# A change to a kernel

A Trainium2 kernel in raw Bass. Each change is traced through the code before it is run; then its result is given, and at the end why.

## The kernel

This version passes the check below.

~~~python
from contextlib import ExitStack
import concourse.bass as bass
from concourse import mybir
F32 = mybir.dt.float32
I32 = mybir.dt.int32
ALU = mybir.AluOpType
ACT = mybir.ActivationFunctionType
P = 128
QUAD = 32
QUADS = P // QUAD
def build_tower(nc, ids, dense_ctx_t, tables, W1, b1, W2, b2, W3, out):
    batch, FEATS = ids.shape
    D = tables[0].shape[1]
    TILES = batch // P
    CTX = dense_ctx_t.shape[0]
    H1, H2 = W2.shape
    H1C, H2C = H1 // P, H2 // P
    COLS = FEATS - 1
    SLOTS = -(-COLS // QUADS)
    LAST_Q = COLS - QUADS * (SLOTS - 1)
    K_LAST = QUAD * LAST_Q + CTX
    BANKF = 4
    FGROUPS = [list(range(f, min(f + BANKF, FEATS))) for f in range(0, FEATS, BANKF)]
    NFG = len(FGROUPS)
    SG, GB, UB = QUADS, 4, 2
    UNITG = GB * UB
    UNITS = P // (SG * UNITG)
    with ExitStack() as ctx:
        def sb(name, shape, dt=F32):
            return ctx.enter_context(nc.sbuf_tensor(name, shape, dt))
        def pb(name, shape):
            return ctx.enter_context(nc.psum_tensor(name, shape, F32))
        def sem(name):
            return ctx.enter_context(nc.semaphore(name))
        ids_sb = sb("ids_sb", [P, TILES, FEATS], I32)
        emb = sb("emb", [P, FEATS, D])
        embT = sb("embT", [P, P, QUAD])
        pairs = sb("pairs", [P, TILES, SLOTS, P])
        w1_sb = sb("w1_sb", [P, SLOTS, H1])
        w2_sb = sb("w2_sb", [P, H1C, H2])
        w3_sb = sb("w3_sb", [P, H2C])
        b1_sb = sb("b1_sb", [P, H1C])
        b2_sb = sb("b2_sb", [P, H2C])
        h1T = sb("h1T", [P, H1C, P])
        h2T = sb("h2T", [P, H2C, P])
        y_sb = sb("y_sb", [P, TILES])
        ident = sb("ident", [P, P])
        tr_ps = pb("tr_ps", [P, 2, BANKF, P])
        gram_ps = pb("gram_ps", [P, 2, UNITG, P])
        mlp_a = pb("mlp_a", [P, 4, P])
        mlp_b = pb("mlp_b", [P, 4, P])
        ids_loaded = sem("ids_loaded")
        gathered = [sem(f"gathered{g}") for g in range(NFG)]
        zeroed = sem("zeroed")
        ident_zero = sem("ident_zero")
        ident_ready = sem("ident_ready")
        w1_loaded = sem("w1_loaded")
        ctx_loaded = sem("ctx_loaded")
        rest_loaded = sem("rest_loaded")
        transposed = sem("transposed")
        embT_by_dve = sem("embT_by_dve")
        embT_by_act = sem("embT_by_act")
        gram_done = sem("gram_done")
        pairs_by_dve = sem("pairs_by_dve")
        pairs_by_act = sem("pairs_by_act")
        h1_done = sem("h1_done")
        relu1_by_act = sem("relu1_by_act")
        relu1_by_dve = sem("relu1_by_dve")
        h2_done = sem("h2_done")
        relu2_done = sem("relu2_done")
        y_done = sem("y_done")
        y_copied = sem("y_copied")
        stored = sem("stored")
        DVE_FG = [g for g in range(NFG) if g % 2 == 0]
        ACT_FG = [g for g in range(NFG) if g % 2 == 1]
        NDVE, NACT = len(DVE_FG), len(ACT_FG)
        block = ctx.enter_context(nc.Block())
        @block.sync
        def _(sp):
            sp.dma_start(ids_sb[:, :, :], ids.rearrange("(p t) f -> p t f", t=TILES)).then_inc(ids_loaded, 16)
            sp.dma_start(b1_sb[:, :], b1).then_inc(rest_loaded, 16)
            sp.dma_start(b2_sb[:, :], b2).then_inc(rest_loaded, 16)
            sp.dma_start(w3_sb[:, :], W3).then_inc(rest_loaded, 16)
            sp.dma_start(w2_sb[:, :, :], W2.rearrange("(c k) n -> k c n", k=P)).then_inc(rest_loaded, 16)
            sp.wait_ge(zeroed, 1)
            row = 0
            for j in range(1, FEATS):
                a, q = divmod(j - 1, QUADS)
                sp.dma_start(w1_sb[QUAD * q:QUAD * q + j, a, :], W1[row:row + j, :]).then_inc(w1_loaded, 16)
                row += j
            sp.dma_start(w1_sb[QUAD * LAST_Q:K_LAST, SLOTS - 1, :], W1[row:row + CTX, :]).then_inc(w1_loaded, 16)
            sp.dma_start(pairs[QUAD * LAST_Q:K_LAST, :, SLOTS - 1, :], dense_ctx_t).then_inc(ctx_loaded, 16)
            sp.wait_ge(y_copied, 1)
            sp.dma_start(out.rearrange("(p t) o -> p (t o)", t=TILES), y_sb[:, :]).then_inc(stored, 16)
            sp.wait_ge(stored, 16)
        @block.gpsimd
        def _(pool):
            nc.gpsimd.memset(ident[:, :], 0.0).then_inc(ident_zero, 1)
            pool.wait_ge(ident_zero, 1)
            nc.gpsimd.affine_select(out=ident[:, :], in_=ident[:, :], compare_op=ALU.not_equal, fill=1.0,
                                    base=0, pattern=[[-1, P]], channel_multiplier=1).then_inc(ident_ready, 1)
            pool.wait_ge(ids_loaded, 16)
            for t in range(TILES):
                for g, group in enumerate(FGROUPS):
                    if t > 0:
                        pool.wait_ge(transposed, NFG * (t - 1) + g + 1)
                    for f in group:
                        pool.indirect_dma_start(emb[:, f, :], None, tables[f],
                                                bass.IndirectOffsetOnAxis(ids_sb[:, t, f:f + 1], 0),
                                                ).then_inc(gathered[g], 16)
        @block.tensor
        def _(pe):
            pe.wait_ge(ident_ready, 1)
            with pe.Fori(0, TILES) as t:
                for g, group in enumerate(FGROUPS):
                    pe.wait_ge(gathered[g], t * (16 * len(group)) + 16 * len(group))
                    if g >= 2:
                        if g % 2 == 0:
                            pe.wait_ge(embT_by_dve, t * NDVE + g // 2)
                        else:
                            pe.wait_ge(embT_by_act, t * NACT + g // 2)
                    for k, f in enumerate(group):
                        last = nc.tensor.transpose(tr_ps[:, g % 2, k, :], emb[:, f, :], ident[:, :])
                    last.then_inc(transposed, 1)
                pe.wait_ge(embT_by_dve, t * NDVE + NDVE)
                pe.wait_ge(embT_by_act, t * NACT + NACT)
                for u in range(UNITS):
                    if u >= 2:
                        pe.wait_ge(pairs_by_dve, t * UNITS + (u - 1))
                        pe.wait_ge(pairs_by_act, t * UNITS + (u - 1))
                    for g in range(UNITG):
                        p0 = SG * (UNITG * u + g)
                        last = nc.tensor.matmul(gram_ps[:, u % 2, g, 0:SG * COLS],
                                                embT[:, p0:p0 + SG, :],
                                                embT[:, p0:p0 + SG, 1:FEATS], start=True, stop=True)
                    last.then_inc(gram_done, 1)
                pe.wait_ge(pairs_by_dve, t * UNITS + UNITS)
                pe.wait_ge(pairs_by_act, t * UNITS + UNITS)
                pe.wait_ge(w1_loaded, 16 * (COLS + 1))
                pe.wait_ge(ctx_loaded, 16)
                for n in range(H1C):
                    bank = mlp_a if n < 2 else mlp_b
                    for a in range(SLOTS):
                        K = P if a < SLOTS - 1 else K_LAST
                        last = nc.tensor.matmul(bank[:, n % 2, :], w1_sb[0:K, a, P * n:P * (n + 1)],
                                                pairs[0:K, bass.ds(t, 1), a, :],
                                                start=(a == 0), stop=(a == SLOTS - 1))
                    if n % 2 == 1:
                        last.then_inc(h1_done, 1)
                pe.wait_ge(rest_loaded, 16 * 4)
                pe.wait_ge(relu1_by_act, t + 1)
                pe.wait_ge(relu1_by_dve, t + 1)
                for m in range(H2C):
                    for c in range(H1C):
                        last = nc.tensor.matmul(mlp_a[:, m, :], w2_sb[:, c, P * m:P * (m + 1)], h1T[:, c, :],
                                                start=(c == 0), stop=(c == H1C - 1))
                last.then_inc(h2_done, 1)
                pe.wait_ge(relu2_done, t + 1)
                for m in range(H2C):
                    last = nc.tensor.matmul(mlp_b[:, 2, bass.ds(t, 1)], h2T[:, m, :], w3_sb[:, m:m + 1],
                                            start=(m == 0), stop=(m == H2C - 1))
                last.then_inc(y_done, 1)
        def move_pairs(copy, u, s, t):
            for q in range(QUADS):
                slots = SLOTS if q < LAST_Q else SLOTS - 1
                src = gram_ps[QUAD * s:QUAD * (s + 1), u % 2, :, COLS * s + q:COLS * s + q + QUADS * (slots - 1) + 1:QUADS]
                p0 = SG * UNITG * u
                dst = pairs[QUAD * q:QUAD * (q + 1), bass.ds(t, 1), 0:slots, p0 + s:p0 + SG * UNITG:SG]
                last = copy(dst.rearrange("r o a g -> r (o g) a"), src)
            return last
        def move_embT(copy, g):
            group = FGROUPS[g]
            return copy(embT[:, :, group[0]:group[-1] + 1],
                        tr_ps[:, g % 2, 0:len(group), :].rearrange("d f p -> d p f"))
        @block.vector
        def _(dve):
            nc.vector.memset(w1_sb[:, :, :], 0.0).then_inc(zeroed, 1)
            nc.vector.memset(embT[:, :, FEATS:QUAD], 0.0)
            with dve.Fori(0, TILES) as t:
                for g in DVE_FG:
                    dve.wait_ge(transposed, t * NFG + (g + 1))
                    move_embT(nc.vector.tensor_copy, g).then_inc(embT_by_dve, 1)
                for u in range(UNITS):
                    dve.wait_ge(gram_done, t * UNITS + (u + 1))
                    for s in (0, 1):
                        last = move_pairs(nc.vector.tensor_copy, u, s, t)
                    last.then_inc(pairs_by_dve, 1)
                dve.wait_ge(h1_done, t * 2 + 2)
                for n in (2, 3):
                    last = nc.vector.tensor_scalar(h1T[:, n, :], mlp_b[:, n % 2, :], b1_sb[:, n:n + 1], 0.0,
                                                   ALU.add, ALU.max)
                last.then_inc(relu1_by_dve, 1)
            dve.wait_ge(y_done, TILES)
            nc.vector.tensor_copy(y_sb[:, :], mlp_b[:, 2, 0:TILES]).then_inc(y_copied, 1)
        @block.scalar
        def _(act):
            act.wait_ge(rest_loaded, 16 * 4)
            with act.Fori(0, TILES) as t:
                for g in ACT_FG:
                    act.wait_ge(transposed, t * NFG + (g + 1))
                    move_embT(nc.scalar.copy, g).then_inc(embT_by_act, 1)
                for u in range(UNITS):
                    act.wait_ge(gram_done, t * UNITS + (u + 1))
                    for s in (2, 3):
                        last = move_pairs(nc.scalar.copy, u, s, t)
                    last.then_inc(pairs_by_act, 1)
                act.wait_ge(h1_done, t * 2 + 1)
                for n in (0, 1):
                    last = nc.scalar.activation(h1T[:, n, :], mlp_a[:, n % 2, :], ACT.Relu, bias=b1_sb[:, n:n + 1])
                last.then_inc(relu1_by_act, 1)
                act.wait_ge(h2_done, t + 1)
                for m in range(H2C):
                    last = nc.scalar.activation(h2T[:, m, :], mlp_a[:, m, :], ACT.Relu, bias=b2_sb[:, m:m + 1])
                last.then_inc(relu2_done, 1)
def kernel(**inputs):
    import numpy as np
    import concourse.bacc as bacc
    from concourse.bass_utils import run_bass_kernel_spmd
    tiles = inputs["ids"].shape[0] // P
    ctx = inputs["dense_ctx"]
    feats = inputs["ids"].shape[1]
    laid = {
        "ids": inputs["ids"],
        "ctx_t": ctx.reshape(P, tiles, ctx.shape[1]).transpose(2, 1, 0),
        "W1": inputs["W_top1"],
        "b1": inputs["b_top1"].reshape(-1, P).T,
        "W2": inputs["W_top2"],
        "b2": inputs["b_top2"].reshape(-1, P).T,
        "W3": inputs["W_top3"].reshape(-1, P).T,
    }
    for f in range(feats):
        laid[f"tbl_{f}"] = inputs[f"tbl_{f}"]
    nc = bacc.Bacc("TRN2", target_bir_lowering=False, num_devices=1)
    arrays, aps = {}, {}
    for name, a in laid.items():
        a = np.ascontiguousarray(a)
        arrays[f"in_{name}"] = a
        aps[name] = nc.dram_tensor(f"in_{name}", a.shape, mybir.dt.from_np(a.dtype), kind="ExternalInput").ap()
    out = nc.dram_tensor("out_y", (inputs["ids"].shape[0], 1), F32, kind="ExternalOutput").ap()
    build_tower(nc, aps["ids"], aps["ctx_t"], [aps[f"tbl_{f}"] for f in range(feats)],
                aps["W1"], aps["b1"], aps["W2"], aps["b2"], aps["W3"], out)
    r = run_bass_kernel_spmd(nc, [arrays], core_ids=[0])
    return r.results[0]["out_y"]
~~~

## The check

Each version is built for the chip and then run in the instruction-level simulator with its race detector on. The run must end, and the outputs must be finite and agree with the reference within bounds. A version can fail by a data race, a semaphore race, a deadlock, NaN or inf, wrong values, a read of memory that it has not written, or a refusal by the build. The simulator fills memory that was never written with NaN and refuses most reads of bytes that still belong to an earlier tile.

## Change 1, to the kernel above

~~~diff
--- before.py
+++ after.py
@@ -2,29 +2,50 @@
 import concourse.bass as bass
 from concourse import mybir
 F32 = mybir.dt.float32
+F32R = mybir.dt.float32r
 I32 = mybir.dt.int32
 ALU = mybir.AluOpType
 ACT = mybir.ActivationFunctionType
 P = 128
 QUAD = 32
 QUADS = P // QUAD
-def build_tower(nc, ids, dense_ctx_t, tables, W1, b1, W2, b2, W3, out):
+LOOKED_UP = [4, 6, 7, 8, 11, 12, 15, 20, 21]
+ROWS_K = 125
+def runs(features):
+    out = []
+    for n, f in enumerate(features):
+        if out and out[-1][1] + out[-1][2] == f:
+            out[-1][2] += 1
+        else:
+            out.append([n, f, 1])
+    return out
+def build_tower(nc, ids, ids_by_feature, dense_ctx_t, tables, W1, b1, W2, b2, W3, out):
     batch, FEATS = ids.shape
     D = tables[0].shape[1]
     TILES = batch // P
     CTX = dense_ctx_t.shape[0]
     H1, H2 = W2.shape
     H1C, H2C = H1 // P, H2 // P
-    COLS = FEATS - 1
-    SLOTS = -(-COLS // QUADS)
-    LAST_Q = COLS - QUADS * (SLOTS - 1)
-    K_LAST = QUAD * LAST_Q + CTX
-    BANKF = 4
-    FGROUPS = [list(range(f, min(f + BANKF, FEATS))) for f in range(0, FEATS, BANKF)]
+    SLOTS = (FEATS - 1 + 1) // QUADS + 1
+    MOVED_SLOTS = 3
+    K_SLOTS = SLOTS - MOVED_SLOTS
+    first_j = QUADS * MOVED_SLOTS - 1
+    room = [[QUAD * q + first_j + q, QUAD * (q + 1)] for q in range(QUADS)]
+    placed = {}
+    for j, rows in sorted([(0, CTX)] + [(j, j) for j in range(1, first_j)], key=lambda x: -x[1]):
+        q = next(q for q in range(QUADS) if room[q][1] - room[q][0] >= rows)
+        placed[j] = room[q][0]
+        room[q][0] += rows
+    LATE = FEATS - QUADS
+    early = [f for f in range(LATE) if f not in LOOKED_UP]
+    FGROUPS = [early[n:n + 4] for n in range(0, len(early), 4)] + [list(range(LATE, FEATS))]
     NFG = len(FGROUPS)
-    SG, GB, UB = QUADS, 4, 2
-    UNITG = GB * UB
-    UNITS = P // (SG * UNITG)
+    NK = len(LOOKED_UP)
+    CH = tables[LOOKED_UP[0]].shape[0] // ROWS_K
+    SPRAY = 120
+    RING = 3
+    SG = QUADS
+    WHOLE, STAGE_A, STAGE_B = (1, FEATS, 8), (1, LATE, 8), (LATE, FEATS, 16)
     with ExitStack() as ctx:
         def sb(name, shape, dt=F32):
             return ctx.enter_context(nc.sbuf_tensor(name, shape, dt))
@@ -33,10 +54,17 @@
         def sem(name):
             return ctx.enter_context(nc.semaphore(name))
         ids_sb = sb("ids_sb", [P, TILES, FEATS], I32)
-        emb = sb("emb", [P, FEATS, D])
-        embT = sb("embT", [P, P, QUAD])
-        pairs = sb("pairs", [P, TILES, SLOTS, P])
-        w1_sb = sb("w1_sb", [P, SLOTS, H1])
+        emb = sb("emb", [P, TILES, sum(map(len, FGROUPS)), D])
+        embT = sb("embT", [P, TILES, P, QUAD])
+        table = sb("table", [P, RING, CH, D])
+        idrow = sb("idrow", [P, RING, batch], I32)
+        hi = sb("hi", [P, 2, CH, D], F32R)
+        lo = sb("lo", [P, 2, CH, D], F32R)
+        onehot = sb("onehot", [P, 2, CH, batch], F32R)
+        row_i = sb("row_i", [P, CH], I32)
+        row_f = sb("row_f", [P, CH])
+        pairs = sb("pairs", [P, 2, SLOTS, P])
+        w1_sb = sb("w1_sb", [P, K_SLOTS, H1])
         w2_sb = sb("w2_sb", [P, H1C, H2])
         w3_sb = sb("w3_sb", [P, H2C])
         b1_sb = sb("b1_sb", [P, H1C])
@@ -45,189 +73,354 @@
         h2T = sb("h2T", [P, H2C, P])
         y_sb = sb("y_sb", [P, TILES])
         ident = sb("ident", [P, P])
-        tr_ps = pb("tr_ps", [P, 2, BANKF, P])
-        gram_ps = pb("gram_ps", [P, 2, UNITG, P])
-        mlp_a = pb("mlp_a", [P, 4, P])
-        mlp_b = pb("mlp_b", [P, 4, P])
+        zero = sb("zero", [P, 1])
+        tr_ps = pb("tr_ps", [P, 2, 4, P])
+        gram_ps = pb("gram_ps", [P, 2, 2 * 4 * P])
+        acc = pb("acc", [P, 2, 4 * P])
         ids_loaded = sem("ids_loaded")
+        table_loaded = [sem(f"table_loaded{r}") for r in range(RING)]
         gathered = [sem(f"gathered{g}") for g in range(NFG)]
-        zeroed = sem("zeroed")
+        w1_zeroed = sem("w1_zeroed")
+        zero_ready = sem("zero_ready")
+        pads_zeroed = sem("pads_zeroed")
         ident_zero = sem("ident_zero")
         ident_ready = sem("ident_ready")
+        rows_ready = sem("rows_ready")
+        row_f_ready = sem("row_f_ready")
+        weights_loaded = sem("weights_loaded")
         w1_loaded = sem("w1_loaded")
-        ctx_loaded = sem("ctx_loaded")
-        rest_loaded = sem("rest_loaded")
+        onehot_ready = sem("onehot_ready")
+        hi_ready = sem("hi_ready")
+        lo_ready = sem("lo_ready")
+        looked_up = sem("looked_up")
+        vectors_out = sem("vectors_out")
         transposed = sem("transposed")
-        embT_by_dve = sem("embT_by_dve")
-        embT_by_act = sem("embT_by_act")
+        embT_by = [sem("embT_by_dve"), sem("embT_by_act")]
         gram_done = sem("gram_done")
         pairs_by_dve = sem("pairs_by_dve")
         pairs_by_act = sem("pairs_by_act")
+        rows_moved = sem("rows_moved")
         h1_done = sem("h1_done")
         relu1_by_act = sem("relu1_by_act")
         relu1_by_dve = sem("relu1_by_dve")
         h2_done = sem("h2_done")
-        relu2_done = sem("relu2_done")
+        relu2_by_act = sem("relu2_by_act")
+        relu2_by_dve = sem("relu2_by_dve")
         y_done = sem("y_done")
         y_copied = sem("y_copied")
         stored = sem("stored")
-        DVE_FG = [g for g in range(NFG) if g % 2 == 0]
-        ACT_FG = [g for g in range(NFG) if g % 2 == 1]
-        NDVE, NACT = len(DVE_FG), len(ACT_FG)
+        EARLY_TR = 2
+        STEPS = [("gram", 0, WHOLE)]
+        for t in range(1, TILES):
+            STEPS += [("transposes", t, g) for g in range(EARLY_TR)] + [("layers", t - 1, None)]
+            if t < TILES - 1:
+                STEPS += [("transposes", t, g) for g in range(EARLY_TR, NFG)] + [("gram", t, WHOLE)]
+            else:
+                STEPS += [("transposes", t, g) for g in range(EARLY_TR, NFG - 1)]
+                STEPS += [("gram", t, STAGE_A), ("h1_early", t, None), ("transposes", t, NFG - 1),
+                          ("gram", t, STAGE_B), ("layers", t, None)]
+        UNITS = {}
+        count, last_unit, moved_from = 0, {}, {}
+        for kind, t, stage in STEPS:
+            if kind == "gram":
+                UNITS[t, stage] = count
+                count += P // (SG * stage[2])
+                last_unit[t] = count
+                moved_from.setdefault(t, count)
+        MOVES = first_j
+        def tr_index(t, g):
+            return t * NFG + g
         block = ctx.enter_context(nc.Block())
         @block.sync
         def _(sp):
+            def load_table(k):
+                f, r = LOOKED_UP[k], k % RING
+                if k >= RING:
+                    sp.wait_ge(lo_ready, k - RING + 1)
+                src = tables[f].rearrange("(k c) d -> k c d", c=CH)
+                sp.dma_start(idrow[0:ROWS_K, r, :],
+                             ids_by_feature[f].partition_broadcast(ROWS_K)).then_inc(table_loaded[r], 16)
+                sp.dma_start(table[0:SPRAY, r, :, :], src[0:SPRAY, :, :]).then_inc(table_loaded[r], 16)
+                sp.dma_start(table[SPRAY:ROWS_K, r, :, :], src[SPRAY:, :, :]).then_inc(table_loaded[r], 16)
             sp.dma_start(ids_sb[:, :, :], ids.rearrange("(p t) f -> p t f", t=TILES)).then_inc(ids_loaded, 16)
-            sp.dma_start(b1_sb[:, :], b1).then_inc(rest_loaded, 16)
-            sp.dma_start(b2_sb[:, :], b2).then_inc(rest_loaded, 16)
-            sp.dma_start(w3_sb[:, :], W3).then_inc(rest_loaded, 16)
-            sp.dma_start(w2_sb[:, :, :], W2.rearrange("(c k) n -> k c n", k=P)).then_inc(rest_loaded, 16)
-            sp.wait_ge(zeroed, 1)
+            for k in range(RING):
+                load_table(k)
+            sp.dma_start(b1_sb[:, :], b1).then_inc(weights_loaded, 16)
+            sp.dma_start(b2_sb[:, :], b2).then_inc(weights_loaded, 16)
+            sp.dma_start(w3_sb[:, :], W3).then_inc(weights_loaded, 16)
+            for k in range(RING, RING + 2):
+                load_table(k)
+            sp.wait_ge(w1_zeroed, 1)
             row = 0
             for j in range(1, FEATS):
-                a, q = divmod(j - 1, QUADS)
-                sp.dma_start(w1_sb[QUAD * q:QUAD * q + j, a, :], W1[row:row + j, :]).then_inc(w1_loaded, 16)
+                a, q = divmod(j + 1, QUADS)
+                at = placed[j] if j in placed else QUAD * q
+                sp.dma_start(w1_sb[at:at + j, max(a - MOVED_SLOTS, 0), :], W1[row:row + j, :]).then_inc(w1_loaded, 16)
                 row += j
-            sp.dma_start(w1_sb[QUAD * LAST_Q:K_LAST, SLOTS - 1, :], W1[row:row + CTX, :]).then_inc(w1_loaded, 16)
-            sp.dma_start(pairs[QUAD * LAST_Q:K_LAST, :, SLOTS - 1, :], dense_ctx_t).then_inc(ctx_loaded, 16)
+            sp.dma_start(w1_sb[placed[0]:placed[0] + CTX, 0, :], W1[row:row + CTX, :]).then_inc(w1_loaded, 16)
+            for k in range(RING + 2, NK):
+                load_table(k)
+            sp.dma_start(w2_sb[:, :, :], W2.rearrange("(c k) n -> k c n", k=P)).then_inc(weights_loaded, 16)
+            for t in range(TILES):
+                sp.wait_ge(pairs_by_dve, moved_from[t])
+                sp.wait_ge(pairs_by_act, moved_from[t])
+                if t > 0:
+                    sp.wait_ge(rows_moved, 16 * MOVES * t)
+                for j in range(1, first_j):
+                    a, q = divmod(j + 1, QUADS)
+                    sp.dma_start(pairs[placed[j]:placed[j] + j, t % 2, MOVED_SLOTS, :],
+                                 pairs[QUAD * q:QUAD * q + j, t % 2, a, :]).then_inc(rows_moved, 16)
+                sp.dma_start(pairs[placed[0]:placed[0] + CTX, t % 2, MOVED_SLOTS, :],
+                             dense_ctx_t[:, t, :]).then_inc(rows_moved, 16)
             sp.wait_ge(y_copied, 1)
             sp.dma_start(out.rearrange("(p t) o -> p (t o)", t=TILES), y_sb[:, :]).then_inc(stored, 16)
             sp.wait_ge(stored, 16)
         @block.gpsimd
         def _(pool):
+            nc.gpsimd.iota(row_i[:, :], pattern=[[1, CH]], base=0, channel_multiplier=CH).then_inc(rows_ready, 1)
             nc.gpsimd.memset(ident[:, :], 0.0).then_inc(ident_zero, 1)
             pool.wait_ge(ident_zero, 1)
             nc.gpsimd.affine_select(out=ident[:, :], in_=ident[:, :], compare_op=ALU.not_equal, fill=1.0,
                                     base=0, pattern=[[-1, P]], channel_multiplier=1).then_inc(ident_ready, 1)
             pool.wait_ge(ids_loaded, 16)
             for t in range(TILES):
+                n = 0
                 for g, group in enumerate(FGROUPS):
                     if t > 0:
-                        pool.wait_ge(transposed, NFG * (t - 1) + g + 1)
+                        pool.wait_ge(gathered[g], 16 * len(group) * t)
                     for f in group:
-                        pool.indirect_dma_start(emb[:, f, :], None, tables[f],
+                        pool.indirect_dma_start(emb[:, t, n, :], None, tables[f],
                                                 bass.IndirectOffsetOnAxis(ids_sb[:, t, f:f + 1], 0),
                                                 ).then_inc(gathered[g], 16)
+                        n += 1
         @block.tensor
         def _(pe):
-            pe.wait_ge(ident_ready, 1)
-            with pe.Fori(0, TILES) as t:
-                for g, group in enumerate(FGROUPS):
-                    pe.wait_ge(gathered[g], t * (16 * len(group)) + 16 * len(group))
-                    if g >= 2:
-                        if g % 2 == 0:
-                            pe.wait_ge(embT_by_dve, t * NDVE + g // 2)
-                        else:
-                            pe.wait_ge(embT_by_act, t * NACT + g // 2)
-                    for k, f in enumerate(group):
-                        last = nc.tensor.transpose(tr_ps[:, g % 2, k, :], emb[:, f, :], ident[:, :])
-                    last.then_inc(transposed, 1)
-                pe.wait_ge(embT_by_dve, t * NDVE + NDVE)
-                pe.wait_ge(embT_by_act, t * NACT + NACT)
-                for u in range(UNITS):
+            def transposes(t, g):
+                n = tr_index(t, g)
+                pe.wait_ge(gathered[g], 16 * len(FGROUPS[g]) * (t + 1))
+                if n >= 2:
+                    pe.wait_ge(embT_by[n % 2], n // 2)
+                first = sum(map(len, FGROUPS[:g]))
+                for k in range(len(FGROUPS[g])):
+                    last = nc.tensor.transpose(tr_ps[:, n % 2, k, :], emb[:, t, first + k, :], ident[:, :])
+                last.then_inc(transposed, 1)
+            def look_up(k):
+                b = k % 2
+                pe.wait_ge(onehot_ready, k + 1)
+                pe.wait_ge(hi_ready, k + 1)
+                if k >= 2:
+                    pe.wait_ge(vectors_out, k - 1)
+                for part, tab in enumerate((hi, lo)):
+                    if part == 1:
+                        pe.wait_ge(lo_ready, k + 1)
+                    for c in range(CH):
+                        last = nc.tensor.matmul(acc[:, b, :], tab[0:ROWS_K, b, c, :], onehot[0:ROWS_K, b, c, :],
+                                                start=(part == 0 and c == 0), stop=(part == 1 and c == CH - 1))
+                last.then_inc(looked_up, 1)
+            def gram(t, stage):
+                lo_j, hi_j, per = stage
+                groups = tr_index(t, NFG if hi_j == FEATS else NFG - 1)
+                pe.wait_ge(embT_by[0], -(-groups // 2))
+                pe.wait_ge(embT_by[1], groups // 2)
+                width = SG * (hi_j - lo_j)
+                step = P if per == 8 else width
+                for n in range(P // (SG * per)):
+                    u = UNITS[t, stage] + n
                     if u >= 2:
-                        pe.wait_ge(pairs_by_dve, t * UNITS + (u - 1))
-                        pe.wait_ge(pairs_by_act, t * UNITS + (u - 1))
-                    for g in range(UNITG):
-                        p0 = SG * (UNITG * u + g)
-                        last = nc.tensor.matmul(gram_ps[:, u % 2, g, 0:SG * COLS],
-                                                embT[:, p0:p0 + SG, :],
-                                                embT[:, p0:p0 + SG, 1:FEATS], start=True, stop=True)
+                        pe.wait_ge(pairs_by_dve, u - 1)
+                        pe.wait_ge(pairs_by_act, u - 1)
+                    for g in range(per):
+                        p0 = SG * (per * n + g)
+                        last = nc.tensor.matmul(gram_ps[:, u % 2, step * g:step * g + width],
+                                                embT[:, t, p0:p0 + SG, :], embT[:, t, p0:p0 + SG, lo_j:hi_j],
+                                                start=True, stop=True)
                     last.then_inc(gram_done, 1)
-                pe.wait_ge(pairs_by_dve, t * UNITS + UNITS)
-                pe.wait_ge(pairs_by_act, t * UNITS + UNITS)
-                pe.wait_ge(w1_loaded, 16 * (COLS + 1))
-                pe.wait_ge(ctx_loaded, 16)
+            def h1_products(t, slots, opens, closes):
                 for n in range(H1C):
-                    bank = mlp_a if n < 2 else mlp_b
-                    for a in range(SLOTS):
-                        K = P if a < SLOTS - 1 else K_LAST
-                        last = nc.tensor.matmul(bank[:, n % 2, :], w1_sb[0:K, a, P * n:P * (n + 1)],
-                                                pairs[0:K, bass.ds(t, 1), a, :],
-                                                start=(a == 0), stop=(a == SLOTS - 1))
-                    if n % 2 == 1:
+                    for a in slots:
+                        last = nc.tensor.matmul(acc[:, n // 2, P * (n % 2):P * (n % 2 + 1)],
+                                                w1_sb[:, a - MOVED_SLOTS, P * n:P * (n + 1)],
+                                                pairs[:, t % 2, a, :],
+                                                start=(opens and n % 2 == 0 and a == slots[0]),
+                                                stop=(closes and a == slots[-1]), skip_group_check=True)
+                    if closes and n % 2 == 1:
                         last.then_inc(h1_done, 1)
-                pe.wait_ge(rest_loaded, 16 * 4)
+            def layers(t):
+                pe.wait_ge(pairs_by_dve, last_unit[t])
+                pe.wait_ge(pairs_by_act, last_unit[t])
+                if t < TILES - 1:
+                    pe.wait_ge(w1_loaded, 16 * FEATS)
+                    in_place = list(range(MOVED_SLOTS + 1, SLOTS))
+                    pe.wait_ge(rows_moved, 16 * MOVES * (t + 1))
+                    h1_products(t, in_place + [MOVED_SLOTS], True, True)
+                else:
+                    h1_products(t, [SLOTS - 1], False, True)
+                pe.wait_ge(weights_loaded, 16 * 4)
                 pe.wait_ge(relu1_by_act, t + 1)
                 pe.wait_ge(relu1_by_dve, t + 1)
                 for m in range(H2C):
                     for c in range(H1C):
-                        last = nc.tensor.matmul(mlp_a[:, m, :], w2_sb[:, c, P * m:P * (m + 1)], h1T[:, c, :],
+                        last = nc.tensor.matmul(acc[:, m, 2 * P:3 * P], w2_sb[:, c, P * m:P * (m + 1)], h1T[:, c, :],
                                                 start=(c == 0), stop=(c == H1C - 1))
-                last.then_inc(h2_done, 1)
-                pe.wait_ge(relu2_done, t + 1)
+                    last.then_inc(h2_done, 1)
+                pe.wait_ge(relu2_by_act, t + 1)
+                pe.wait_ge(relu2_by_dve, t + 1)
                 for m in range(H2C):
-                    last = nc.tensor.matmul(mlp_b[:, 2, bass.ds(t, 1)], h2T[:, m, :], w3_sb[:, m:m + 1],
+                    last = nc.tensor.matmul(acc[:, 1, 3 * P + t:3 * P + t + 1], h2T[:, m, :], w3_sb[:, m:m + 1],
                                             start=(m == 0), stop=(m == H2C - 1))
                 last.then_inc(y_done, 1)
-        def move_pairs(copy, u, s, t):
+            pe.wait_ge(ident_ready, 1)
+            for k in range(NK):
+                if k >= NK - NFG:
+                    transposes(0, k - (NK - NFG))
+                look_up(k)
+            pe.wait_ge(vectors_out, NK)
+            pe.wait_ge(pads_zeroed, 1)
+            for kind, t, arg in STEPS:
+                if kind == "transposes":
+                    transposes(t, arg)
+                elif kind == "gram":
+                    gram(t, arg)
+                elif kind == "layers":
+                    layers(t)
+                else:
+                    pe.wait_ge(pairs_by_dve, moved_from[t])
+                    pe.wait_ge(pairs_by_act, moved_from[t])
+                    pe.wait_ge(rows_moved, 16 * MOVES * (t + 1))
+                    h1_products(t, list(range(MOVED_SLOTS, SLOTS - 1)), True, False)
+        def move_pairs(copy, t, stage, n, s):
+            lo_j, hi_j, per = stage
+            u = UNITS[t, stage] + n
+            cols = hi_j - lo_j
+            step = P if per == 8 else SG * cols
+            view = gram_ps[QUAD * s:QUAD * (s + 1), u % 2, 0:step * per].rearrange("i (g c) -> i g c", g=per)
+            end = (hi_j - 1 + 1) // QUADS + 1
             for q in range(QUADS):
-                slots = SLOTS if q < LAST_Q else SLOTS - 1
-                src = gram_ps[QUAD * s:QUAD * (s + 1), u % 2, :, COLS * s + q:COLS * s + q + QUADS * (slots - 1) + 1:QUADS]
-                p0 = SG * UNITG * u
-                dst = pairs[QUAD * q:QUAD * (q + 1), bass.ds(t, 1), 0:slots, p0 + s:p0 + SG * UNITG:SG]
-                last = copy(dst.rearrange("r o a g -> r (o g) a"), src)
+                a = -(-(lo_j + 1 - q) // QUADS)
+                col = cols * s + QUADS * a + q - 1 - lo_j
+                src = view[:, :, col:col + QUADS * (end - 1 - a) + 1:QUADS]
+                p0 = SG * per * n
+                dst = pairs[QUAD * q:QUAD * (q + 1), t % 2, a:end, p0 + s:p0 + SG * per:SG]
+                last = copy(dst.rearrange("r a g -> r g a"), src)
             return last
-        def move_embT(copy, g):
-            group = FGROUPS[g]
-            return copy(embT[:, :, group[0]:group[-1] + 1],
-                        tr_ps[:, g % 2, 0:len(group), :].rearrange("d f p -> d p f"))
+        def move_vectors(copy, t, g):
+            for k, f, n in runs(FGROUPS[g]):
+                last = copy(embT[:, t, :, f:f + n],
+                            tr_ps[:, tr_index(t, g) % 2, k:k + n, :].rearrange("d f p -> d p f"))
+            return last
         @block.vector
         def _(dve):
-            nc.vector.memset(w1_sb[:, :, :], 0.0).then_inc(zeroed, 1)
-            nc.vector.memset(embT[:, :, FEATS:QUAD], 0.0)
-            with dve.Fori(0, TILES) as t:
-                for g in DVE_FG:
-                    dve.wait_ge(transposed, t * NFG + (g + 1))
-                    move_embT(nc.vector.tensor_copy, g).then_inc(embT_by_dve, 1)
-                for u in range(UNITS):
-                    dve.wait_ge(gram_done, t * UNITS + (u + 1))
-                    for s in (0, 1):
-                        last = move_pairs(nc.vector.tensor_copy, u, s, t)
-                    last.then_inc(pairs_by_dve, 1)
-                dve.wait_ge(h1_done, t * 2 + 2)
-                for n in (2, 3):
-                    last = nc.vector.tensor_scalar(h1T[:, n, :], mlp_b[:, n % 2, :], b1_sb[:, n:n + 1], 0.0,
-                                                   ALU.add, ALU.max)
-                last.then_inc(relu1_by_dve, 1)
+            def transposes(t, g):
+                if tr_index(t, g) % 2 == 0:
+                    dve.wait_ge(transposed, tr_index(t, g) + 1)
+                    move_vectors(nc.vector.tensor_copy, t, g).then_inc(embT_by[0], 1)
+            nc.vector.memset(zero[:, :], 0.0).then_inc(zero_ready, 1)
+            nc.vector.memset(w1_sb[:, :, :], 0.0).then_inc(w1_zeroed, 1)
+            dve.wait_ge(rows_ready, 1)
+            nc.vector.tensor_copy(row_f[:, :], row_i[:, :]).then_inc(row_f_ready, 1)
+            dve.wait_ge(row_f_ready, 1)
+            for k in range(NK):
+                r, b = k % RING, k % 2
+                dve.wait_ge(table_loaded[r], 16 * 3 * (k // RING + 1))
+                if k >= 2:
+                    dve.wait_ge(looked_up, k - 1)
+                for c in range(CH):
+                    last = nc.vector.tensor_scalar(onehot[0:ROWS_K, b, c, :], idrow[0:ROWS_K, r, :],
+                                                   row_f[0:ROWS_K, c:c + 1], None, ALU.is_equal)
+                last.then_inc(onehot_ready, 1)
+                dve.wait_ge(hi_ready, k + 1)
+                nc.vector.tensor_tensor(lo[0:ROWS_K, b, :, :], table[0:ROWS_K, r, :, :], hi[0:ROWS_K, b, :, :],
+                                        ALU.subtract).then_inc(lo_ready, 1)
+                if k > NK - NFG:
+                    transposes(0, k - 1 - (NK - NFG))
+            transposes(0, NFG - 1)
+            for kind, t, arg in STEPS:
+                if kind == "transposes":
+                    transposes(t, arg)
+                elif kind == "gram":
+                    if t >= 2:
+                        dve.wait_ge(h1_done, 2 * (t - 1))
+                    for n in range(P // (SG * arg[2])):
+                        dve.wait_ge(gram_done, UNITS[t, arg] + n + 1)
+                        for s in (0, 1):
+                            last = move_pairs(nc.vector.tensor_copy, t, arg, n, s)
+                        last.then_inc(pairs_by_dve, 1)
+                elif kind == "layers":
+                    dve.wait_ge(weights_loaded, 16 * 4)
+                    dve.wait_ge(h1_done, 2 * t + 2)
+                    for n in (2, 3):
+                        last = nc.vector.tensor_scalar(h1T[:, n, :], acc[:, 1, P * (n % 2):P * (n % 2 + 1)],
+                                                       b1_sb[:, n:n + 1], 0.0, ALU.add, ALU.max)
+                    last.then_inc(relu1_by_dve, 1)
+                    dve.wait_ge(h2_done, 2 * t + 2)
+                    nc.vector.tensor_scalar(h2T[:, 1, :], acc[:, 1, 2 * P:3 * P], b2_sb[:, 1:2], 0.0,
+                                            ALU.add, ALU.max).then_inc(relu2_by_dve, 1)
             dve.wait_ge(y_done, TILES)
-            nc.vector.tensor_copy(y_sb[:, :], mlp_b[:, 2, 0:TILES]).then_inc(y_copied, 1)
+            nc.vector.tensor_copy(y_sb[:, :], acc[:, 1, 3 * P:3 * P + TILES]).then_inc(y_copied, 1)
         @block.scalar
         def _(act):
-            act.wait_ge(rest_loaded, 16 * 4)
-            with act.Fori(0, TILES) as t:
-                for g in ACT_FG:
-                    act.wait_ge(transposed, t * NFG + (g + 1))
-                    move_embT(nc.scalar.copy, g).then_inc(embT_by_act, 1)
-                for u in range(UNITS):
-                    act.wait_ge(gram_done, t * UNITS + (u + 1))
-                    for s in (2, 3):
-                        last = move_pairs(nc.scalar.copy, u, s, t)
-                    last.then_inc(pairs_by_act, 1)
-                act.wait_ge(h1_done, t * 2 + 1)
-                for n in (0, 1):
-                    last = nc.scalar.activation(h1T[:, n, :], mlp_a[:, n % 2, :], ACT.Relu, bias=b1_sb[:, n:n + 1])
-                last.then_inc(relu1_by_act, 1)
-                act.wait_ge(h2_done, t + 1)
-                for m in range(H2C):
-                    last = nc.scalar.activation(h2T[:, m, :], mlp_a[:, m, :], ACT.Relu, bias=b2_sb[:, m:m + 1])
-                last.then_inc(relu2_done, 1)
+            def transposes(t, g):
+                if tr_index(t, g) % 2 == 1:
+                    act.wait_ge(transposed, tr_index(t, g) + 1)
+                    move_vectors(nc.scalar.copy, t, g).then_inc(embT_by[1], 1)
+            def vectors(k):
+                act.wait_ge(looked_up, k + 1)
+                nc.scalar.copy(embT[:, :, :, LOOKED_UP[k]],
+                               acc[:, k % 2, :].rearrange("d (t p) -> d t p", t=TILES)).then_inc(vectors_out, 1)
+            for k in range(NK):
+                r, b = k % RING, k % 2
+                act.wait_ge(table_loaded[r], 16 * 3 * (k // RING + 1))
+                if k >= 2:
+                    act.wait_ge(looked_up, k - 1)
+                nc.scalar.copy(hi[0:ROWS_K, b, :, :], table[0:ROWS_K, r, :, :]).then_inc(hi_ready, 1)
+                if k == 0:
+                    act.wait_ge(zero_ready, 1)
+                    pads = embT[:, :, :, FEATS:QUAD].rearrange("d t p f -> d (t p) f")
+                    nc.scalar.copy(pads, zero[:, :].unsqueeze(2).to_broadcast(list(pads.shape))).then_inc(pads_zeroed, 1)
+                if k >= 1:
+                    vectors(k - 1)
+                if k > NK - NFG:
+                    transposes(0, k - 1 - (NK - NFG))
+            transposes(0, NFG - 1)
+            vectors(NK - 1)
+            for kind, t, arg in STEPS:
+                if kind == "transposes":
+                    transposes(t, arg)
+                elif kind == "gram":
+                    if t >= 2:
+                        act.wait_ge(h1_done, 2 * (t - 1))
+                    for n in range(P // (SG * arg[2])):
+                        act.wait_ge(gram_done, UNITS[t, arg] + n + 1)
+                        for s in (2, 3):
+                            last = move_pairs(nc.scalar.copy, t, arg, n, s)
+                        last.then_inc(pairs_by_act, 1)
+                elif kind == "layers":
+                    act.wait_ge(weights_loaded, 16 * 4)
+                    act.wait_ge(h1_done, 2 * t + 1)
+                    for n in (0, 1):
+                        last = nc.scalar.activation(h1T[:, n, :], acc[:, 0, P * n:P * (n + 1)], ACT.Relu,
+                                                    bias=b1_sb[:, n:n + 1])
+                    last.then_inc(relu1_by_act, 1)
+                    act.wait_ge(h2_done, 2 * t + 1)
+                    nc.scalar.activation(h2T[:, 0, :], acc[:, 0, 2 * P:3 * P], ACT.Relu,
+                                         bias=b2_sb[:, 0:1]).then_inc(relu2_by_act, 1)
 def kernel(**inputs):
     import numpy as np
     import concourse.bacc as bacc
     from concourse.bass_utils import run_bass_kernel_spmd
-    tiles = inputs["ids"].shape[0] // P
-    ctx = inputs["dense_ctx"]
-    feats = inputs["ids"].shape[1]
+    ids, ctx = inputs["ids"], inputs["dense_ctx"]
+    tiles = ids.shape[0] // P
     laid = {
-        "ids": inputs["ids"],
-        "ctx_t": ctx.reshape(P, tiles, ctx.shape[1]).transpose(2, 1, 0),
+        "ids": ids,
+        "ids_by_feature": ids.reshape(P, tiles, -1).transpose(2, 1, 0).reshape(-1, ids.shape[0]),
+        "ctx_t": ctx.reshape(P, tiles, -1).transpose(2, 1, 0),
         "W1": inputs["W_top1"],
         "b1": inputs["b_top1"].reshape(-1, P).T,
         "W2": inputs["W_top2"],
         "b2": inputs["b_top2"].reshape(-1, P).T,
         "W3": inputs["W_top3"].reshape(-1, P).T,
     }
+    feats = ids.shape[1]
     for f in range(feats):
         laid[f"tbl_{f}"] = inputs[f"tbl_{f}"]
     nc = bacc.Bacc("TRN2", target_bir_lowering=False, num_devices=1)
@@ -236,8 +429,8 @@
         a = np.ascontiguousarray(a)
         arrays[f"in_{name}"] = a
         aps[name] = nc.dram_tensor(f"in_{name}", a.shape, mybir.dt.from_np(a.dtype), kind="ExternalInput").ap()
-    out = nc.dram_tensor("out_y", (inputs["ids"].shape[0], 1), F32, kind="ExternalOutput").ap()
-    build_tower(nc, aps["ids"], aps["ctx_t"], [aps[f"tbl_{f}"] for f in range(feats)],
+    out = nc.dram_tensor("out_y", (ids.shape[0], 1), F32, kind="ExternalOutput").ap()
+    build_tower(nc, aps["ids"], aps["ids_by_feature"], aps["ctx_t"], [aps[f"tbl_{f}"] for f in range(feats)],
                 aps["W1"], aps["b1"], aps["W2"], aps["b2"], aps["W3"], out)
     r = run_bass_kernel_spmd(nc, [arrays], core_ids=[0])
     return r.results[0]["out_y"]
~~~

### Trace

1. The hunks, in order.
- Constants: `F32R`, `LOOKED_UP` (nine features), `ROWS_K = 125`, `runs`; new slot layout, `room`/`placed`, `early`, `LATE`, three gram stages.
- Buffers: `emb` and `embT` get a tile axis; `table`, `idrow`, `hi`, `lo`, `onehot`, `row_i`, `row_f` and `zero` are new; `pairs` is double-buffered. PSUM is `tr_ps`, `gram_ps`, `acc`.
- Semaphores: renamed and added, plus a static `STEPS` list replacing `Fori`.
- Sync: table loads, packed W1 rows, row moves inside `pairs`.
- Pool: iota, and gathers only for features not looked up.
- PE: `transposes`, `look_up`, `gram`, `h1_products`, `layers`.
- DVE and ACT: one-hot, hi/lo split, pads, vector and pair moves, relus.
- Host: `ids_by_feature`.

2. Shapes. The input sizes are not printed. The layout fits FEATS = 27: `LATE` = 23, `SLOTS` = 27//4+1 = 7. `acc[:, b, :]` viewed as `(t p)` needs TILES = 4, and the transposes need D = 128. `early` has 14 features, so groups are 4,4,4,2 and [23..26], NFG = 5. The arguments below on tile count use 4.

3. Space. PSUM: 2 + 4 + 2 banks = 8, exactly full. SBUF: `embT` is 65,536 bytes per partition and `emb` 36,864. With CH = 8 `onehot` is 32,768, and all buffers come to about 190 KiB, under the usable 208 KiB. CH itself is unseen, so no refusal can be read from it.

4. Slot arithmetic. j sits at `divmod(j+1, 4)`. Slot 3 holds j = 11..14 in the first 11+q rows of quadrant q, as `room` assumes. WHOLE, q = 0: a = ceil(2/4) = 1, column 4+0-2 = 2, which is j = 3. STAGE_A: end = 23//4+1 = 6, so slots 0..5. STAGE_B: a = 6 for all q, column 4s+q, end = 7. Indices close.

5. Do the lookup buffers race? The table reload waits `lo_ready >= k - RING + 1`; DVE issues one-hot before lo, and lo waits for `hi_ready`. `hi`, `lo` and `onehot` reuse waits for `looked_up >= k-1`. `acc` reuse waits for `vectors_out >= k-1`. Each `table_loaded[r]` wait takes the full 48 per round, and the next round is issued only after it was met.

6. Can the prologue lock? PE at k = 6 runs `transposes(0, 2)`, waiting for `embT_by[0] >= 1`. being PE's wait, DVE gives that after its k = 5, which needs of PE `looked_up >= 4` and `transposed >= 1`. At k = 7 PE wants `embT_by[1] >= 1`; ACT gives it at its k = 6 after `vectors(5)`, which needs `looked_up >= 6`, given by PE at k = 5. At k = 8 PE wants `embT_by[0] >= 2`, from DVE k = 7. No cycle appears.

7. Row moves. `MOVES` = 11: ten rows plus context. SP waits for `moved_from[t]` and the previous rounds' full `rows_moved`. `pairs` reuse at t >= 2 waits `h1_done >= 2*(t-1)`, the whole of tile t-2. W1 counts 26 + 1 loads = FEATS, as waited for.

8. Accumulation in `acc`. Only n = 0 and n = 2 have `start`. The Trainium skill's PSUM page says such a start clears the whole bank's bits, so n = 1 and 3 overwrite on first touch and then add. `h1_early` opens the groups and the last `layers` closes them; transposes and STAGE_B between them use other banks. The y columns keep their data when later starts clear bits. ACT reads bank 0 after `h1_done` while PE writes bank 1; h2 likewise, one bank per m.

9. Now every byte of the new `embT` read by gram. For tiles 0..2, WHOLE waits for all five groups; nine features come from `vectors`, and columns 27..31 from `pads`. For the last tile, STEPS is
`[("gram", t, STAGE_A), ("h1_early", t, None), ("transposes", t, NFG - 1), ("gram", t, STAGE_B), ...]`.
STAGE_A sets `groups = tr_index(3, 4)` = 19, waiting for even 10 and odd 9, which is groups 0..3 of tile 3. Features 23..26 of tile 3 are in group 4.

10. Does STAGE_A avoid features 23..26? Its moving operand does: `embT[:, t, p0:p0 + SG, lo_j:hi_j]` stops at 23. Its stationary operand does not: `embT[:, t, p0:p0 + SG, :]` takes all 32 columns, so columns 23..26 of tile 3 are read.

11. Who else could have written those columns?
- `vectors` writes only `embT[:, :, :, LOOKED_UP[k]]`, whose largest index is 21.
- `pads` is `embT[:, :, :, FEATS:QUAD]`, starting at 27.
- `move_vectors` of group 4 for t = 3 needs `transposed >= 20`, which PE raises only after STAGE_A and `h1_early` in its own program order.
- An earlier tile's values cannot stand in: `embT` is `[P, TILES, P, QUAD]`, and tile 3 has its own bytes. In the old kernel the single `embT` was complete before each gram.

So the bytes were never written when read, on every schedule. The conclusion does not depend on 27: those of features `LATE..FEATS-1` that are not in `LOOKED_UP` are always missing here.

12. Is the garbage harmless? Those columns become gram rows 23..26 of each sample. `move_pairs` copies all 32 rows, so `pairs` rows 32q+23..26 of slots 0..5 get NaN. Slot 3 is partly overwritten by moved rows, but slots 4 and 5 are not. `h1_products` contracts all 128 rows: the W1 rows there are zero, and zero times NaN is NaN. The damage reaches h1 of the last tile; zero weights do not close it.

13. Remaining places. STAGE_B waits for 10 and 10, complete, and slot 6 is written in all quadrants by j = 23..26. `row_f` reads a fully written `row_i`. One-hot and hi/lo use the same 125 partitions that the loads fill. The float32r matmul takes operands all declared F32R; the Trainium skill does not say more of its build rules.

14. Weighing. Slots, counts and locks close. The certain fault is STAGE_A of the last tile loading never-written stationary columns of `embT`. The read comes first and NaN in h1 follows, so the forecast is a read of unwritten memory, with NaN as its nearest alternative name.

Verdict before the run: it reads memory that it has not written, or goes out of bounds (chance of passing: 5 in 100).

### Result

The version read memory that it had not written, or went out of bounds.

~~~text
RuntimeError: Attempt to read data for sbuf tensor embT (id: 8) accessed memory that's partially uninitialized
~~~

## Trying a fix

Step 10 found this fault, with steps 9 and 11. The message's `embT` is the stationary operand of the last tile's STAGE_A; its unwritten part is columns 23..26 of tile 3. The number 8 is only the tensor's id.

~~~diff
--- before.py
+++ after.py
@@ -376,5 +376,5 @@
                 if k == 0:
                     act.wait_ge(zero_ready, 1)
-                    pads = embT[:, :, :, FEATS:QUAD].rearrange("d t p f -> d (t p) f")
+                    pads = embT[:, :, :, LATE:QUAD].rearrange("d t p f -> d (t p) f")
                     nc.scalar.copy(pads, zero[:, :].unsqueeze(2).to_broadcast(list(pads.shape))).then_inc(pads_zeroed, 1)
                 if k >= 1:
~~~

STAGE_A then reads zeros in columns 23..26, and those gram rows meet zero W1 rows; STAGE_B reads the real vectors. New risk: the zeros now share bytes with group 4's moves. The zeroing precedes `vectors(0)`, which PE awaits through `vectors_out` before it raises `transposed` for that group, so DVE and ACT overwrite later. No space or count changes. A hidden second fault, perhaps in the lookup's values, remains possible. Chance of passing: 87 in 100.

The patched version passed the check.

The pass confirms for the simulator that `embT` is fully written when STAGE_A reads it, and that group 4's later moves over the zeros do not race; the patched version was not run on a chip. It cures the fault and keeps STAGE_A before the last transposes. The cost is zeros also written in tiles 0..2, which never need them. `LATE:QUAD` in tile `TILES - 1` alone would do, with `FEATS:QUAD` kept for the others.

## Why change 1 failed

The check decides the case: an ordinary matmul may not read memory that the version has not written, even where the product is later met by zero weights. Before the change, PE waited for every group of a tile before its single gram, so a full-width stationary operand was always written.

On a chip the effect is unclear: finite leftovers would meet zero weights, while NaN or inf bits would spoil the last tile.

The trace in hindsight. Steps 9 to 11 decided it: the wait that leaves out one group, the full-width stationary operand, and the list of writers. All three hold when recounted.

Step 4's "so slots 0..5" and step 12's "of slots 0..5 get NaN" are false for quadrants 0 and 1: `a` = ceil((2 - q)/4) is 1 there, so those copies begin at slot 1; only quadrants 2 and 3 write slot 0. The spread to h1 in step 12 was not run.

Steps 2 and 3 rest on sizes not printed (27 features, CH = 8). The patched version's pass settles, for the build and the simulator, the space and float32r doubts of steps 3 and 13, and it agrees with step 6, which found no lock.

To carry over. When a change runs a matmul before all its inputs are produced, check the stationary operand's full slice as well as the moving one, and find a writer before that read for every column, padding included.
